# Patch tower with top-magnitude masking, attention and top-two expert routing

A Trainium2 kernel in raw Bass, and a series of changes to it. Each change is traced through the code, then its result is given.

Each engine runs its own instruction stream, and named semaphores order them: an instruction raises one on completion and a consumer waits for a count. After the convolution tower, `select` finds a magnitude threshold per row, and the vector engine masks `Z` in place before the tensor engine transposes it for the QKV products. Attention runs image by image as a pipeline over the tensor, scalar and vector engines, with buffers such as `qk_b`, `p_sb`, `v_b` and `o_b` doubled by image parity and the values and outputs passing through DRAM scratch. The attention output is masked by a second `select` and projected into `H`. Eight experts are then streamed through two weight slots, and `route` gives each token the weights of its two best experts.

## The inputs

The reference program's inputs, by name, type and shape:

~~~text
x: float32 [16, 3, 128, 128]
cls_tok: float32 [1, 1, 192]
L0_tok_pl_w: float32 [192, 3, 16, 16]
L0_tok_pl_b: float32 [192]
L0_tok_pl_dw: float32 [192, 1, 3, 3]
L0_tok_pl_pw: float32 [192, 192, 1, 1]
L0_tok_pl_pwb: float32 [192]
L0_tok_pg_w1: float32 [192, 768, 1, 1]
L0_tok_pg_b1: float32 [192]
L0_tok_pg_dw: float32 [192, 1, 3, 3]
L0_tok_pg_pw: float32 [192, 192, 1, 1]
L0_tok_pg_pwb: float32 [192]
L0_tok_pg_w2: float32 [192, 192, 1, 1]
L0_tok_pg_b2: float32 [192]
L0_tok_alpha: float32 [1, 192, 1, 1]
L0_tok_f1_dw: float32 [192, 1, 3, 3]
L0_tok_f1_pw: float32 [192, 192, 1, 1]
L0_tok_f1_pwb: float32 [192]
L0_tok_f2_dw: float32 [192, 1, 3, 3]
L0_tok_f2_pw: float32 [192, 192, 1, 1]
L0_tok_f2_pwb: float32 [192]
L0_tok_f3_dw: float32 [192, 1, 3, 3]
L0_tok_f3_pw: float32 [192, 192, 1, 1]
L0_tok_f3_pwb: float32 [192]
L0_tok_ln_g: float32 [192]
L0_tok_ln_b: float32 [192]
L0_tok_cls: float32 [1, 1, 192]
L0_attn_gamma: float32 [192]
L0_attn_beta: float32 [192]
L0_attn_w_qkv: float32 [2304, 192]
L0_attn_w_out: float32 [192, 768]
L0_attn_b_out: float32 [192]
L0_attn_sparsity: float32 []
L0_ffn_router_w: float32 [8, 192]
L0_ffn_Wg: float32 [8, 768, 192]
L0_ffn_Wu: float32 [8, 768, 192]
L0_ffn_Wd: float32 [8, 192, 768]
~~~

## The kernel

This version passes the check below. Parts that the changes do not touch are left out, as marked.

~~~python
from contextlib import ExitStack
import concourse.bass as bass
from concourse import mybir
F32 = mybir.dt.float32
F32R = mybir.dt.float32r
BF16 = mybir.dt.bfloat16
I32 = mybir.dt.int32
U32 = mybir.dt.uint32
ALU = mybir.AluOpType
ACT = mybir.ActivationFunctionType
AX = mybir.AxisListType
B, C, IMG, PATCH = 16, 3, 128, 16
G = IMG // PATCH
S = G * G
D = 192
HD = D // 2
NP_ = B * S
NT = NP_ + 2 * B
BH = B // 2
HALF = NP_ // 2
KC = C * PATCH * PATCH // 128
HEADS, DH = 12, 64
INNER = HEADS * DH
KEYS = S + 2
TT = 9
E, HID = 8, 4 * D
HC = HID // 128
EPS = 1e-5
PASSES = 5
ROWS = [128] * 8 + [NT - NP_]
ACT_TILES = (7, 5)
EARLY = 6
DVE_ROWS = 6
# ... lines 34 to 38 left out
V_TILES = [0, 1, 2, 3, 8, 4, 5, 6, 7]
V_FIRST = 5
BLOCKS = [(0, 3, 384), (3, 3, 384), (6, 3, NT - 768)]
def build_tower(nc, patches, plw, w1t, haar, ident_d, vecs_d, dws_d, pws_d, rows_d, sparsity, wqkv_d, wout_d,
                router_d, iota_d, wgu_d, wd_d, out):
    ctx = ExitStack()
    with ctx:
        o_scr = nc.dram_tensor("o_scratch", (NT, INNER), F32, kind="Internal").ap()
        v_scr = nc.dram_tensor("v_scratch", (NT, HEADS * (DH + 1)), F32, kind="Internal").ap()
        plan = {}
        def place(zone, name, shape, dt):
            n = 1
            for k in shape[1:]:
                n *= k
            n *= 2 if dt == BF16 else 4
            at = (plan[zone] + 31) // 32 * 32
            plan[zone] = at + n
            assert plan[zone] <= FREE1, (name, plan[zone])
            return nc.alloc_sbuf_tensor_at(name, list(shape), dt, offset=at)
        def sem(name):
            return ctx.enter_context(nc.semaphore(name))
        def due(v):
            return not (isinstance(v, int) and v <= 0)
        plan["kept"] = FREE0
# ... lines 63 to 65 left out
        H = place("kept", "H", [128, TT, D], F32)
# ... lines 67 to 70 left out
        router_l = place("kept", "router_l", [128, E], F32R)
        below = place("kept", "below", [128, 2, INNER], F32)
        iota = place("kept", "iota", [128, E], F32)
        gate = place("kept", "gate", [HD, 4, 2], F32)
        bn = place("kept", "bn", [128, TT, 6], F32)
        mv = place("kept", "mv", [128, TT, 2], F32)
        rstd = place("kept", "rstd", [128, 4, TT], F32)
        wsum = place("kept", "wsum", [128, 2, 96], F32)
        wabs = place("kept", "wabs", [128, 2], F32)
        wscale = place("kept", "wscale", [128, 8], F32)
        qrank = place("kept", "qrank", [128, 7], F32)
        thr = place("kept", "thr", [128, TT], I32)
        cand = place("kept", "cand", [128, TT], I32)
# ... lines 84 to 127 left out
        Z = place("att", "Z", [128, TT, 256], F32)
        AB = place("att", "AB", [128, TT, D], F32)
        XH = place("att", "XH", [128, 2, NT], F32R)
        XL = place("att", "XL", [128, NT], F32R)
        QKT = place("att", "QKT", [128, 12, NT], F32)
        qk_b = [place("att", f"qk_b{r}", [128, 12, KEYS], F32) for r in range(2)]
        v_b = [place("att", f"v_b{r}", [KEYS, HEADS, DH + 1], F32) for r in range(2)]
        s_sb = place("att", "s_sb", [KEYS, HEADS, KEYS], F32)
        p_sb = [place("att", f"p_sb{r}", [KEYS, HEADS, KEYS], F32) for r in range(2)]
        pT_sb = [place("att", f"pT_sb{r}", [KEYS, HEADS, KEYS], F32) for r in range(2)]
        o_b = [place("att", f"o_b{r}", [KEYS, HEADS, DH], F32) for r in range(2)]
        mx = place("att", "mx", [KEYS, 4, HEADS], F32)
        plan["values"] = plan["att"]
        vt = place("values", "vt", [128, TT, HEADS, DH + 1], F32)
        O = place("att", "O", [128, TT, INNER], F32)
        plan["out"] = W0
        OA = place("out", "OA", [128, TT, INNER], F32)
        OH = place("out", "OH", [128, HC, NT], F32R)
        OL = place("out", "OL", [128, HC, NT], F32R)
        assert plan["out"] <= plan["att"] - TT * INNER * 4
        O_AT = plan["att"] - TT * INNER * 4
# ... lines 149 to 169 left out
        PS = ctx.enter_context(nc.psum_tensor("PS", [128, 8, 512], F32))
# ... lines 171 to 212 left out
        JOBS = [("loc", 0), ("loc", 1), ("g", 0), (PW_PL, 0), ("g", 1), (PW_PG, 0), (PW_G2, 0), (PW_PL, 1), (PW_PG, 1),
                (PW_G2, 1), (PW_F1, 0), (PW_F1, 1), (PW_F2, 0), (PW_F2, 1), (PW_F3, 0), (PW_F3, 1)]
        DWS = [(DW_PL, 0), (DW_PL, 1), (DW_PG, 0), (DW_PG, 1), (DW_F1, 0), (DW_F1, 1), (DW_F2, 0), (DW_F2, 1), (DW_F3, 0),
# ... lines 216 to 245 left out
        def _(sp):
            sp.dma_start(haar_sb[:], haar).then_inc(l_fold, 16)
            sp.dma_start(w1_sb[:], w1t).then_inc(l_fold, 16)
            sp.dma_start(plw_sb[:], plw).then_inc(l_plw, 16)
            for h in range(2):
                for k in range(0, KC, 2):
                    c = slice(h * HALF, (h + 1) * HALF)
                    sp.dma_start(patch[:, k:k + 2, c], patches[:, k:k + 2, c]).then_inc(l_patch[h][k // 2], 16)
            def store_o(b, r):
                sp.wait_ge(o_ready, b + 1)
                sp.dma_start(o_scr[patch_rows(b), :], o_b[r][0:S].rearrange("p h d -> p (h d)")).then_inc(o_stored[r], 16)
                sp.dma_start(o_scr[NP_:NT, :].rearrange("(k b) n -> k b n", k=2)[:, bass.ts(b, 1), :],
                             o_b[r][S:KEYS].rearrange("p h d -> p (h d)").unsqueeze(1)).then_inc(o_stored[r], 16)
            def load_v(b, r):
                if due(b - 1):
                    sp.wait_ge(pv_done, b - 1)
                sp.dma_start(v_b[r][0:S].rearrange("p h d -> p (h d)"), v_scr[patch_rows(b), :]).then_inc(v_loaded[r], 16)
                sp.dma_start(v_b[r][S:KEYS].rearrange("p h d -> p (h d)").unsqueeze(1),
                             v_scr[NP_:NT, :].rearrange("(k b) n -> k b n", k=2)[:, bass.ts(b, 1), :]).then_inc(v_loaded[r], 16)
            for i, t in enumerate(V_TILES):
                sp.wait_ge(qkv_copied_a, i + 1)
                sp.wait_ge(qkv_copied_d, i + 1)
                sp.dma_start(v_scr[t * 128:t * 128 + ROWS[t], :], vt[0:ROWS[t], t].rearrange("p h d -> p (h d)"))\
                  .then_inc(v_stored[i // V_FIRST], 16)
            sp.wait_ge(v_stored[0], 16 * V_FIRST)
            load_v(0, 0)
            load_v(1, 1)
            sp.wait_ge(v_stored[1], 16 * (TT - V_FIRST))
            for half in range(2):
                with sp.Fori(half * (BH // 2), (half + 1) * (BH // 2) - half) as j:
                    for r in range(2):
                        store_o(2 * j + r, r)
                        load_v(2 * j + 2 + r, r)
                if half:
                    store_o(B - 2, 0)
                    store_o(B - 1, 1)
                sp.wait_ge(o_stored[0], 16 * BH * (half + 1))
                sp.wait_ge(o_stored[1], 16 * BH * (half + 1))
                for t in range(4 * half, 4 * half + 4 + half):
                    sp.dma_start(O[0:ROWS[t], t, :], o_scr[t * 128:t * 128 + ROWS[t], :]).then_inc(l_o[t], 16)
            def load_expert(e):
                if due(3 * e):
                    sp.wait_ge(w_lo, 3 * e)
                sp.dma_start(raw_a[:], wgu_d[bass.ts(e, 1), 0:128, :].rearrange("e p n -> (e p) n")).then_inc(l_exp, 16)
                for half in range(2):
                    sp.dma_start(raw_b[64 * half:64 * half + 64, :],
                                 wgu_d[bass.ts(e, 1), 128:D, :].rearrange("e p n -> (e p) n")).then_inc(l_exp, 16)
                sp.dma_start(raw_d[:], wd_d[bass.ts(e, 1)].rearrange("e p c n -> (e p) c n")).then_inc(l_exp, 16)
            load_expert(0)
            with sp.Fori(1, E) as e:
                load_expert(e)
            sp.wait_ge(down_added, E * TT)
            for b in range(B):
                h, i = b // BH, b % BH
                sp.dma_start(out[b, 2:KEYS, :].rearrange("(t s) d -> s t d", t=4), H[i::BH, 4 * h:4 * h + 4, :])\
                    .then_inc(stored, 16)
            for k in range(2):
                sp.dma_start(out[:, k, :], H[16 * k:16 * k + 16, 8, :]).then_inc(stored, 16)
            sp.wait_ge(stored, 18 * 16)
        @block.gpsimd
        def _(pool):
            pool.dma_start(ident[:], ident_d).then_inc(l_ident, 16)
            pool.memset(padA[:], 0.0).then_inc(pads_zero, 1)
            pool.memset(padB[:], 0.0).then_inc(pads_zero, 1)
            pool.memset(H[:, 8, :], 0.0).then_inc(h8_zero, 1)
            pool.dma_start(rows[:], rows_d[0:6, :].partition_broadcast(128)).then_inc(l_rows, 16)
            pool.dma_start(qrank[:, 0:1], sparsity.partition_broadcast(128)).then_inc(l_small, 16)
            pool.dma_start(iota[:], iota_d).then_inc(l_small, 16)
            pool.dma_start(router[:, 0, :], router_d[0:128, :]).then_inc(l_small, 16)
            for half in range(2):
                pool.dma_start(router[64 * half:64 * half + 64, 1, :], router_d[128:D, :]).then_inc(l_small, 16)
            pool.wait_ge(h8_zero, 1)
            for k in range(2):
                pool.dma_start(H[16 * k:16 * k + 16, 8, :], rows_d[CLS0 + k, :].partition_broadcast(16)).then_inc(l_cls, 16)
            for n in range(10):
                for tap in range(1, 9):
                    pool.wait_ge(product_done, 18 * n + 2 * tap + 2)
                    if due(8 * n + tap - 1):
                        pool.wait_ge(sum_done, 8 * n + tap - 1)
                    f, h = DWS[n]
                    dst = dw_out[f][:, :, h * HALF + DVE_ROWS * G * BH:(h + 1) * HALF]
                    pool.tensor_tensor(dst, dst, products[:, tap - 1], ALU.add).then_inc(sum_done, 1)
            def rests(e, r):
                pool.wait_ge(w_hi, 3 * (e + 1))
                if not (isinstance(e, int) and e < 2):
                    if due(TT * (e - 1)):
                        pool.wait_ge(down_done, TT * (e - 1))
                pool.tensor_tensor(Wl[r][:], raw_a[:], Wh[r].bitcast(F32)[:], ALU.subtract).then_inc(w_lo, 1)
                pool.wait_ge(w_lo, 3 * e + 1)
                pool.tensor_tensor(Wm[r][64:128, :], raw_b[64:128, :], Wm[r].bitcast(F32)[64:128, :],
                                   ALU.subtract).then_inc(w_lo, 1)
                pool.wait_ge(w_lo, 3 * e + 2)
                pool.tensor_tensor(Dhl[r][:, :, D:2 * D], raw_d[:], Dhl[r].bitcast(F32)[:, :, 0:D], ALU.subtract).then_inc(w_lo, 1)
            rests(0, 0)
            rests(1, 1)
            with pool.Fori(1, E // 2) as j:
                rests(2 * j, 0)
                rests(2 * j + 1, 1)
        @block.scalar
        def _(act):
            act.dma_start(vecs[:], vecs_d).then_inc(l_vecs, 16)
            act.dma_start(dws[:], dws_d).then_inc(l_dws, 16)
            act.dma_start(wq_raw[:, 0, :], wqkv_d[0:128, :]).then_inc(l_wqkv, 16)
            for half in range(2):
# ... lines 350 to 355 left out
            for pc in range(2):
                act.activation(wf_sb[:, pc:pc + 3:2, :],
                               PS[:, 4 + 2 * pc, 0:2 * D].rearrange("p (c d) -> p c d", c=2), ACT.Copy).then_inc(fold_copied, 1)
                act.activation(wf_sb[:, 4 + pc, :], PS[:, 5 + 2 * pc, 0:D], ACT.Copy).then_inc(fold_copied, 1)
            act.wait_ge(pads_zero, 2)
            def copy_job(j):
# ... lines 362 to 365 left out
                for m in range(2):
# ... lines 367 to 383 left out
                    else:
                        ins = act.activation(t1[:, m, c], ps, ACT.Relu, bias=bias)
                ins.then_inc(job_copied, 1)
            def products_of(n, first=0, last=9):
                f, h = DWS[n]
                act.wait_ge(job_copied, job(source[f], h))
                if f in (DW_F1, DW_F3):
                    act.wait_ge(mix_done, 2 * h + (2 if f == DW_F1 else 6))
                if f in last_use:
                    act.wait_ge(job_done, job(last_use[f], h))
                for tap in range(first, last):
                    if n and tap:
                        act.wait_ge(sum_done, 8 * (n - 1) + tap)
                    for m in range(2):
                        dst, src, w = tap_args(n, tap, m, DVE_ROWS, G)
                        if tap:
                            dst = products[:, tap - 1, m, :].rearrange("p (y n) -> p y n", y=G - DVE_ROWS)
                        act.activation(dst, src, ACT.Copy, scale=w).then_inc(product_done, 1)
            act.wait_ge(l_dws, 16)
            for step in ("c0", "p0", "c1", "p1", "c2", "p2", "c3", "c4", "a3", "c5", "b3", "c6", "c7",
# ... lines 404 to 410 left out
            def sqrt(n):
                if due(n):
                    act.wait_ge(var_ready, n)
                act.activation(rstd[:, 1, :], rstd[:, 0, :], ACT.Sqrt).then_inc(std_ready, 1)
            for n in range(3):
                sqrt(n + 1)
            act.wait_ge(abs_in, 1)
            act.wait_ge(asum_set, 1)
            for t in range(TT):
                act.activation(AB[0:ROWS[t], t, :], Z[0:ROWS[t], t, 0:D], ACT.Abs,
                               accum_out=asum[0:ROWS[t], t:t + 1]).then_inc(abs_done, 1)
            def sign_counts(which, mag, n):
                for p in range(PASSES - 1):
                    act.wait_ge(lev_ready[which], p + 1)
                    for t in range(ACT_TILES[which], TT):
                        i = p * (TT - ACT_TILES[which]) + t - ACT_TILES[which]
                        if i >= 2:
                            act.wait_ge(signs_done[which], i - 1)
                        act.activation(act_junk[0:ROWS[t], i % 2, 0:n], mag[0:ROWS[t], t, :], ACT.Sign,
                                       bias=lev[0:ROWS[t], t:t + 1], scale=-1.0,
                                       accum_out=signs[0:ROWS[t], t:t + 1]).then_inc(signs_done[which], 1)
            sign_counts(0, AB, D)
            for n in range(6):
                g, c = n // 2, n % 2
                w = 512 if g < 2 else 32
                act.wait_ge(xT_done, n + 1)
                act.activation(XH[:, c, 512 * g:512 * g + w], PS[:, 3 * c + g, 0:w], ACT.Copy).then_inc(xh_done, 1)
            act.wait_ge(ones_set, 1)
            for i, t in enumerate(V_TILES):
                act.wait_ge(qkv_done, 2 * i + 1)
                act.activation(vt[0:ROWS[t], t, 0:6, 0:DH],
                               PS[0:ROWS[t], qkv_bank(2 * i), 0:6 * DH].rearrange("p (h d) -> p h d", h=6),
                               ACT.Copy).then_inc(qkv_copied_a, 1)
            for q in range(0, 36, 2):
                act.wait_ge(qkv_done, 2 * TT + q + 1)
                act.activation(QKT[:, q // 3, 352 * (q % 3):352 * (q % 3) + 352], PS[:, qkv_bank(2 * TT + q), 0:352],
                               ACT.Copy).then_inc(qkv_copied_a, 1)
            def copy_pT(b, r):
                act.wait_ge(pT_done, b + 1)
                if due(b - 1):
                    act.wait_ge(pv_done, b - 1)
                act.activation(pT_sb[r][:].rearrange("p (k h) n -> p k h n", k=2),
                               PS[0:KEYS, 4:6, 0:6 * KEYS].rearrange("p k (h n) -> p k h n", h=6),
                               ACT.Copy).then_inc(pT_copied, 1)
            def exp(b, r):
                act.wait_ge(shifted, b + 1)
                if due(b - 1):
                    act.wait_ge(pT_done, b - 1)
                act.activation(p_sb[r][:], s_sb[:], ACT.Exp, scale=wscale[0:KEYS, 4:5]).then_inc(exp_done, 1)
            exp(0, 0)
            copy_pT(0, 0)
            exp(1, 1)
            def magnitudes(tiles):
                for t in tiles:
                    act.wait_ge(l_o[t], 16)
                    act.activation(OA[0:ROWS[t], t, :], O[0:ROWS[t], t, :], ACT.Abs,
                                   accum_out=asum[0:ROWS[t], t:t + 1]).then_inc(abs_done, 1)
            def act_images(j):
                for k in range(2):
                    copy_pT(2 * j + (k - 1), 1 - k)
                    exp(2 * j + k, k)
            act_images(1)
            for first, end in ((2, EARLY), (EARLY, B // 2)):
                with act.Fori(first, end) as j:
                    act_images(j)
                if end == EARLY:
                    magnitudes(range(4))
            copy_pT(B - 1, 1)
            def highs(e, r):
                act.wait_ge(l_exp, 64 * (e + 1))
                if not (isinstance(e, int) and e < 2):
                    if due(TT * (e - 1)):
                        act.wait_ge(down_done, TT * (e - 1))
                act.activation(Wh[r][:], raw_a[:], ACT.Copy).then_inc(w_hi, 1)
                act.activation(Wm[r][:], raw_b[:], ACT.Copy).then_inc(w_hi, 1)
                act.activation(Dhl[r][:, :, 0:D], raw_d[:], ACT.Copy).then_inc(w_hi, 1)
            magnitudes(range(4, TT))
            sign_counts(1, OA, INNER)
            highs(0, 0)
            for t in range(TT):
                act.wait_ge(oT_done, t + 1)
                act.activation(OH[:, :, t * 128:t * 128 + ROWS[t]].rearrange("p (k c) n -> p k c n", k=2),
                               PS[:, 2 * (t % 3):2 * (t % 3) + 2, 0:384].rearrange("p k (c n) -> p k c n", c=3)[:, :, :, 0:ROWS[t]],
                               ACT.Copy).then_inc(oh_done, 1)
            sqrt(4)
            for t in range(TT):
                act.wait_ge(xfT_done, t + 1)
                act.activation(XFh[:, :, t * 128:t * 128 + ROWS[t]],
                               PS[:, t % 4, 0:256].rearrange("p (c n) -> p c n", c=2)[:, :, 0:ROWS[t]],
                               ACT.Copy).then_inc(xfh_done, 1)
            for n in range(3):
                act.wait_ge(lgT_done, n + 1)
                act.activation(lgT[:, 352 * n:352 * n + 352], PS[0:E, 5 + n, 0:352], ACT.Copy).then_inc(lgT_copied, 1)
            def act_block(e2, k):
                n, w = k % 3, BLOCKS[k % 3][2]
                for m in range(HC + 1):
                    if m < HC:
                        i = 6 * k + m
                        act.wait_ge(gu_done, 36 * e2 + i + 1)
                        if due(36 * e2 + i - 1):
                            act.wait_ge(hp_done, 36 * e2 + i - 1)
                        act.activation(sg[m % 2][:, 0:w], PS[:, 2 * (i % 3), 0:w], ACT.Silu).then_inc(silu_done, 1)
                    if m > 0:
                        i = 6 * k + m - 1
                        act.wait_ge(hp_done, 36 * e2 + i + 1)
                        if k >= 2 or not isinstance(e2, int):
                            if due(18 * e2 + 3 * (k - 1)):
                                act.wait_ge(down_done, 18 * e2 + 3 * (k - 1))
                        act.activation(hH[k % 2][:, m - 1, 0:w], hp[(m - 1) % 2][:, 0:w], ACT.Copy).then_inc(hh_done, 1)
            for k in range(6):
                act_block(0, k)
                if k == 0:
                    act.wait_ge(diff_ready, 1)
                    act.activation(topw[:, 1, :], topw[:, 0, :], ACT.Exp).then_inc(exp2_done, 1)
                    highs(1, 1)
                if k == 4:
                    highs(2, 0)
            with act.Fori(1, E // 2 - 1) as e2:
                for k in range(6):
                    act_block(e2, k)
                    if k == 0:
                        highs(2 * e2 + 1, 1)
                    if k == 4:
                        highs(2 * e2 + 2, 0)
            for k in range(6):
                act_block(E // 2 - 1, k)
                if k == 0:
                    highs(E - 1, 1)
        @block.tensor
        def _(pe):
            pe.wait_ge(l_fold, 32)
            for pc in range(2):
                for bank, c0, n in ((4 + 2 * pc, 0, 2 * D), (5 + 2 * pc, 2 * D, D)):
                    for k in range(2):
# ... lines 545 to 548 left out
            for j, (kind, h) in enumerate(JOBS):
# ... lines 550 to 588 left out
                if j == 0:
# ... lines 590 to 592 left out
                    pe.matmul(PS[:, 7, 1:2], ones[:, :], wabs[:, 1:2], start=True, stop=True).then_inc(wmean_ready, 1)
            def sum_far(which):
                pe.wait_ge(far_ready, which + 1)
                pe.matmul(PS[:, 0, 0:1], ones[:], far[:], start=True, stop=True).then_inc(far_summed, 1)
            sum_far(0)
            pe.wait_ge(l_ident, 16)
            for g in range(3):
                for c in range(2):
                    for t in range(4 * g, min(4 * g + 4, TT)):
                        pe.wait_ge(masked1, TT + t + 1)
                        tr = pe.transpose(PS[:, 3 * c + g, (t % 4) * 128:(t % 4) * 128 + ROWS[t]],
                                          Z[0:ROWS[t], t, c * 128:c * 128 + 128], ident[0:ROWS[t], 0:ROWS[t]])
                    tr.then_inc(xT_done, 1)
            pe.wait_ge(xh_done, 6)
            pe.wait_ge(xl_done, 6)
            for i in range(2 * TT + 36):
                if due((i - 8) // 2 + 1):
                    pe.wait_ge(qkv_copied_a if i % 2 == 0 else qkv_copied_d, (i - 8) // 2 + 1)
                if i < 2 * TT:
                    t, k = V_TILES[i // 2], i % 2
# ... lines 613 to 627 left out
            def scores(b, r):
                pe.wait_ge(qkb_ready, b + 1)
                if due(b - 1):
                    pe.wait_ge(shifted, b - 1)
                for h in range(HEADS):
                    p = 64 * (h % 2)
                    mm = pe.matmul(PS[0:KEYS, 2 * r + h % 2, (h // 2) * KEYS:(h // 2 + 1) * KEYS],
                                   qk_b[r][p:p + 64, h // 2, :], qk_b[r][p:p + 64, 6 + h // 2, :],
                                   start=True, stop=True)
                mm.then_inc(scores_done, 1)
            def transposed(b, r):
                pe.wait_ge(exp_done, b + 1)
                if due(b):
                    pe.wait_ge(pT_copied, b)
                for h in range(HEADS):
                    tr = pe.transpose(PS[0:KEYS, 4 + h // 6, (h % 6) * KEYS:(h % 6 + 1) * KEYS], p_sb[r][:, h, :],
                                      ident[0:KEYS, 0:KEYS])
                tr.then_inc(pT_done, 1)
            def weighted(b, r):
                pe.wait_ge(pT_copied, b + 1)
                pe.wait_ge(v_loaded[r], 16 * (b - r) + 32)
                if due(b):
                    pe.wait_ge(o_ready, b)
                for h in range(HEADS):
                    mm = pe.matmul(PS[0:KEYS, 6 + h // 6, (h % 6) * (DH + 1):(h % 6 + 1) * (DH + 1)], pT_sb[r][:, slot(h), :],
                                   v_b[r][:, h, :], start=True, stop=True)
                mm.then_inc(pv_done, 1)
            pe.wait_ge(qkv_copied_a, TT + 18)
            pe.wait_ge(qkv_copied_d, TT + 18)
            scores(0, 0)
            scores(1, 1)
            transposed(0, 0)
            def pe_images(j):
                for k in range(2):
                    scores(2 * j + k, k)
                    transposed(2 * j + (k - 1), 1 - k)
                    weighted(2 * j + (k - 2), k)
            pe_images(1)
            with pe.Fori(2, B // 2) as j:
                pe_images(j)
            transposed(B - 1, 1)
            weighted(B - 2, 0)
            weighted(B - 1, 1)
            pe.wait_ge(o_ready, B)
            def turn_o(t):
                pe.wait_ge(masked2, t + 1)
                if due(t - 2):
                    pe.wait_ge(ol_done, t - 2)
                for c in range(HC):
                    tr = pe.transpose(PS[:, 2 * (t % 3) + c // 3, (c % 3) * 128:(c % 3) * 128 + ROWS[t]],
                                      O[0:ROWS[t], t, 128 * c:128 * c + 128], ident[0:ROWS[t], 0:ROWS[t]])
                tr.then_inc(oT_done, 1)
            def project(t):
                pe.wait_ge(oh_done, t + 1)
# ... lines 682 to 775 left out
        def _(dve):
            count = [0]
            def link(*steps):
                for ins in steps:
                    count[0] += 1
                    ins.then_inc(dve_done, 1)
                dve.wait_ge(dve_done, count[0])
# ... lines 783 to 896 left out
            def count_all(step, base, mag, n, level, tiles=TT):
# ... lines 898 to 902 left out
                dve.wait_ge(step, base + tiles)
            def select_by_bits(step, mag, n, k):
                dve.memset(thr[:], 0).then_inc(step, 1)
                dve.memset(bitf[:], float(1 << 30)).then_inc(step, 1)
                dve.wait_ge(step, 2)
                with dve.Fori(0, 31) as i:
                    base = 14 * i + 2
                    dve.tensor_copy(biti[:], bitf[:]).then_inc(step, 1)
                    dve.wait_ge(step, base + 1)
                    dve.tensor_tensor(cand[:], thr[:], biti[:], ALU.bitwise_or).then_inc(step, 1)
                    dve.wait_ge(step, base + 2)
                    count_all(step, base + 2, mag, n, cand.bitcast(F32))
                    dve.scalar_tensor_tensor(hitb[:], cnt[:], qrank[:, k:k + 1], bitf[:], ALU.is_gt, ALU.mult).then_inc(step, 1)
                    dve.wait_ge(step, base + 12)
                    dve.tensor_tensor(thr[:], thr[:], hitb[:], ALU.bitwise_or).then_inc(step, 1)
                    dve.tensor_scalar(bitf[:], bitf[:], 0.5, None, ALU.mult).then_inc(step, 1)
                    dve.wait_ge(step, base + 14)
            def select(which, mag, n, k, start, slope):
                link(dve.tensor_scalar(inv[:], asum[:], 1.0 / (n * n * slope), None, ALU.mult))
                dve.tensor_scalar(lev[:], asum[:], qrank[:, 0:1], start / n, ALU.mult, ALU.mult)\
                   .then_inc(lev_ready[which], 1)
                dve.wait_ge(lev_ready[which], 1)
                far_, step, moved, square, fit, weight, near, top = (work[:, i] for i in range(8))
                a = ACT_TILES[which]
                for p in range(PASSES):
                    e, before = err[:, p % 2], err[:, (p + 1) % 2]
                    if p < PASSES - 1:
                        count_all(count_done[which][p], 0, mag, n, lev, a)
                        dve.wait_ge(signs_done[which], (p + 1) * (TT - a))
                        link(dve.tensor_scalar(e[:, 0:a], cnt[:, 0:a], qrank[:, 2 + k:3 + k], None, ALU.subtract),
                             dve.tensor_scalar(e[:, a:TT], signs[:, a:TT], -0.5, qrank[:, 4 + k:5 + k], ALU.mult, ALU.add))
                    else:
                        count_all(count_done[which][p], 0, mag, n, lev)
                        link(dve.tensor_scalar(e, cnt[:], qrank[:, 2 + k:3 + k], None, ALU.subtract))
                        link(dve.tensor_tensor(square, e, e, ALU.mult))
                        link(dve.tensor_scalar(far_, square, 16.0, None, ALU.is_ge))
                        break
                    if p == 0:
                        link(dve.tensor_tensor(square, e, e, ALU.mult),
                             dve.tensor_tensor(near, e, inv[:], ALU.mult))
                        link(dve.scalar_tensor_tensor(step, square, 16.0, near, ALU.is_ge, ALU.mult))
                    else:
                        link(dve.tensor_tensor(square, e, e, ALU.mult),
                             dve.tensor_tensor(moved, before, e, ALU.subtract))
                        link(dve.scalar_tensor_tensor(near, square, 16.0, e, ALU.is_ge, ALU.mult),
                             dve.tensor_tensor(fit, step, moved, ALU.mult),
                             dve.tensor_tensor(weight, moved, moved, ALU.mult))
                        link(dve.scalar_tensor_tensor(fit, inv[:], 30.0, fit, ALU.mult, ALU.add),
                             dve.tensor_scalar(weight, weight, 30.0, None, ALU.add))
                        link(dve.reciprocal(weight, weight),
                             dve.tensor_tensor(top, fit, near, ALU.mult))
                        link(dve.tensor_tensor(inv[:], fit, weight, ALU.mult),
                             dve.tensor_tensor(step, top, weight, ALU.mult))
                    dve.tensor_tensor(lev[:], lev[:], step, ALU.add).then_inc(lev_ready[which], 1)
                    dve.wait_ge(lev_ready[which], p + 2)
                link(dve.memset(work[32:64, 0, 8:9], 0.0))
                link(dve.memset(work[64:128, 0, 8:9], 0.0))
                dve.tensor_reduce(far[:, 0:1], work[:, 0], AX.X, ALU.add).then_inc(far_ready, 1)
                for t in range(TT):
                    p = ROWS[t]
                    dve.scalar_tensor_tensor(below[0:p, t % 2, 0:n], mag[0:p, t, :], lev[0:p, t:t + 1], mag[0:p, t, :],
                                             ALU.is_lt, ALU.mult).then_inc(below_done, 1)
                    dve.wait_ge(below_done, 2 * TT * which + 2 * t + 1)
                    dve.max(top8[0:p, t, :], below[0:p, t % 2, 0:n]).then_inc(below_done, 1)
                    dve.wait_ge(below_done, 2 * TT * which + 2 * t + 2)
                link(dve.tensor_scalar(work[:, 1], cnt[:], qrank[:, k:k + 1], -1.0, ALU.subtract, ALU.mult))
                link(dve.tensor_tensor(pick[:], iota[:].unsqueeze(1).to_broadcast([128, TT, 8]),
                                       work[:, 1].unsqueeze(2).to_broadcast([128, TT, 8]), ALU.is_gt))
                link(dve.scalar_tensor_tensor(pick[:].rearrange("p t e -> p (t e)"), pick[:].rearrange("p t e -> p (t e)"),
                                              3e38, top8[:].rearrange("p t e -> p (t e)"), ALU.mult, ALU.add))
                link(dve.tensor_reduce(thr.bitcast(F32)[:], pick[:], AX.X, ALU.min))
                dve.wait_ge(far_summed, which + 1)
                link(dve.tensor_copy(far_i[0:1, :], PS[0:1, 0, 0:1]))
                left = dve.value_load(far_i[0:1, 0:1], min_val=0, max_val=NT)
                with dve.If(left > 0):
                    select_by_bits(bit_step[which], mag, n, k)
            dve.wait_ge(abs_done, TT)
            select(0, AB, D, 1, 1.43, 0.566)
            for dst, src in ((slice(D, 256), slice(128, D)), (slice(0, D), slice(0, D))):
                if dst.start == 0:
                    dve.wait_ge(masked1, TT)
                for t in range(TT):
                    p = ROWS[t]
                    dve.scalar_tensor_tensor(Z[0:p, t, dst], AB[0:p, t, src], thr.bitcast(F32)[0:p, t:t + 1],
                                             Z[0:p, t, src], ALU.is_ge, ALU.mult).then_inc(masked1, 1)
            for n in range(6):
                g, c = n // 2, n % 2
                w = 512 if g < 2 else 32
                cs = slice(512 * g, 512 * g + w)
# ... lines 992 to 1011 left out
            def qk_copies(b, r):
                if due(b - 1):
                    dve.wait_ge(scores_done, b - 1)
                a, c = batch_cols(QKT, b)
                dve.tensor_copy(qk_b[r][:, :, 0:S], a)
                dve.tensor_copy(qk_b[r][:, :, S:KEYS].unsqueeze(3), c).then_inc(qkb_ready, 1)
            def shift(b, r):
                dve.wait_ge(scores_done, b + 1)
                sc = PS[0:KEYS, 2 * r:2 * r + 2, 0:6 * KEYS].rearrange("p k (h n) -> p k h n", h=6)
                m = mx[:, r, :].rearrange("p (k h) -> p k h", k=2)
                if due(b - 1):
                    dve.wait_ge(shifted, b - 1)
                dve.tensor_reduce(m, sc, AX.X, ALU.max).then_inc(max_done, 1)
                dve.wait_ge(max_done, b + 1)
                if due(b):
                    dve.wait_ge(exp_done, b)
                dve.tensor_tensor(s_sb[:].rearrange("p (k h) n -> p k h n", k=2), sc,
                                  m.unsqueeze(3).to_broadcast([KEYS, 2, 6, KEYS]), ALU.subtract).then_inc(shifted, 1)
            def normalize(b, r):
                dve.wait_ge(pv_done, b + 1)
                pv = PS[0:KEYS, 6:8, 0:6 * (DH + 1)].rearrange("p k (h d) -> p k h d", h=6)
                rc = mx[:, 2 + r, :].rearrange("p (k h) -> p k h", k=2)
                if due(b - 1):
                    dve.wait_ge(o_ready, b - 1)
                dve.reciprocal(rc.unsqueeze(3), pv[:, :, :, DH:DH + 1]).then_inc(recip_done, 1)
                dve.wait_ge(recip_done, b + 1)
                if not (isinstance(b, int) and b < 2):
                    if due(16 * b - 16 * r):
                        dve.wait_ge(o_stored[r], 16 * b - 16 * r)
                dve.tensor_tensor(o_b[r][:].rearrange("p (k h) d -> p k h d", k=2), pv[:, :, :, 0:DH],
                                  rc.unsqueeze(3).to_broadcast([KEYS, 2, 6, DH]), ALU.mult).then_inc(o_ready, 1)
            qk_copies(0, 0)
            qk_copies(1, 1)
            shift(0, 0)
            qk_copies(2, 0)
            shift(1, 1)
            def dve_images(j):
                for k in range(2):
                    if k:
                        qk_copies(2 * j + 2, 0)
                    else:
                        qk_copies(2 * j + 1, 1)
                    shift(2 * j + k, k)
                    normalize(2 * j + (k - 2), k)
            dve_images(1)
            with dve.Fori(2, B // 2 - 1) as j:
                dve_images(j)
            qk_copies(B - 1, 1)
            shift(B - 2, 0)
            normalize(B - 4, 0)
            shift(B - 1, 1)
            normalize(B - 3, 1)
            normalize(B - 2, 0)
            normalize(B - 1, 1)
            dve.wait_ge(abs_done, 2 * TT)
            select(1, OA, INNER, 2, 1.74, 0.489)
            for t in range(TT):
                p = ROWS[t]
                dve.scalar_tensor_tensor(O[0:p, t, :], OA[0:p, t, :], thr.bitcast(F32)[0:p, t:t + 1], O[0:p, t, :],
                                         ALU.is_ge, ALU.mult).then_inc(masked2, 1)
            def rest_o(t):
                dve.wait_ge(oh_done, t + 1)
                cs = slice(t * 128, t * 128 + ROWS[t])
                dve.tensor_tensor(OL[:, :, cs].rearrange("p (k c) n -> p k c n", k=2),
                                  PS[:, 2 * (t % 3):2 * (t % 3) + 2, 0:384].rearrange("p k (c n) -> p k c n", c=3)[:, :, :, 0:ROWS[t]],
                                  OH.bitcast(F32)[:, :, cs].rearrange("p (k c) n -> p k c n", k=2),
                                  ALU.subtract).then_inc(ol_done, 1)
            def add_projection(t):
                p = ROWS[t]
                dve.wait_ge(proj_done, t + 1)
                dve.scalar_tensor_tensor(H[0:p, t, :], PS[0:p, 6 + t % 2, 0:D], wscale[0:p, 5:6], H[0:p, t, :],
                                         ALU.mult, ALU.add).then_inc(proj_added, 1)
            rest_o(0)
            for t in range(TT):
                if t + 1 < TT:
                    rest_o(t + 1)
                add_projection(t)
            dve.wait_ge(proj_added, TT)
            norm(H, X6, TT)
            dve.tensor_copy(X6[:, :, D:256], X6[:, :, 128:D]).then_inc(x6_ready, 1)
            for t in range(TT):
                dve.wait_ge(xfh_done, t + 1)
                cs = slice(t * 128, t * 128 + ROWS[t])
                dve.tensor_tensor(XFl[:, :, cs], PS[:, t % 4, 0:256].rearrange("p (c n) -> p c n", c=2)[:, :, 0:ROWS[t]],
                                  XFh.bitcast(F32)[:, :, cs], ALU.subtract).then_inc(xfl_done, 1)
            def hidden(e2, k):
                w = BLOCKS[k % 3][2]
                for m in range(HC + 1):
                    if m < HC:
                        i = 6 * k + m
                        dve.wait_ge(silu_done, 36 * e2 + i + 1)
                        if not (isinstance(e2, int) and e2 == 0 and i < 2):
                            if due(36 * e2 + i - 1):
                                dve.wait_ge(hl_done, 36 * e2 + i - 1)
                        dve.tensor_tensor(hp[m % 2][:, 0:w], sg[m % 2][:, 0:w], PS[:, 2 * (i % 3) + 1, 0:w],
                                          ALU.mult).then_inc(hp_done, 1)
                    if m > 0:
                        i = 6 * k + m - 1
                        dve.wait_ge(hh_done, 36 * e2 + i + 1)
                        dve.tensor_tensor(hL[k % 2][:, m - 1, 0:w], hp[(m - 1) % 2][:, 0:w],
                                          hH[k % 2].bitcast(F32)[:, m - 1, 0:w], ALU.subtract).then_inc(hl_done, 1)
            def add_down(e2, k):
                n = k % 3
                for i in range(3):
                    t = BLOCKS[n][0] + i
                    d = 3 * k + i
                    p = ROWS[t]
                    dve.wait_ge(down_done, 18 * e2 + d + 1)
                    if due(18 * e2 + d - 8 if d >= 8 or not isinstance(e2, int) else 0):
                        dve.wait_ge(down_added, 18 * e2 + d - 8 if d >= 8 or not isinstance(e2, int) else 0)
                    w = wE[0:p, t, k // 3:k // 3 + 1] if isinstance(e2, int) else wE[0:p, t, bass.ts(e2 * 2 + k // 3, 1)]
                    if isinstance(e2, int):
# ... lines 1124 to 1129 left out
            def route():
# ... lines 1131 to 1140 left out
                link(ins)
                dve.tensor_tensor(topw[:, 0, :], top8[:, :, 1], top8[:, :, 0], ALU.subtract).then_inc(diff_ready, 1)
                link(dve.tensor_copy(idxf[:], idx8[:, :, 0:2]))
                dve.wait_ge(exp2_done, 1)
                link(dve.tensor_scalar(topw[:, 2, :], topw[:, 1, :], 1.0, None, ALU.add))
                link(dve.reciprocal(topw[:, 2, :], topw[:, 2, :]))
                link(dve.tensor_tensor(topw[:, 3, :], topw[:, 1, :], topw[:, 2, :], ALU.mult))
                for t in range(TT):
                    for k in range(2):
                        ins = dve.tensor_scalar(wsel[:, k, t, :], iota[:], idxf[:, t, k:k + 1], topw[:, 2 + k, t:t + 1],
                                                ALU.is_equal, ALU.mult)
                link(ins)
                link(dve.tensor_tensor(wE[:], wsel[:, 0], wsel[:, 1], ALU.add))
            def dve_pair(e2):
                hidden(e2, 0)
                if isinstance(e2, int):
                    route()
                for k in range(1, 6):
                    hidden(e2, k)
                    add_down(e2, k - 1)
                add_down(e2, 5)
# ... lines 1162 to 1173 left out
def kernel(**inputs):
# ... lines 1175 to 1187 left out
    arrays = {
# ... lines 1189 to 1202 left out
        "iota": c(np.tile(np.arange(E, dtype=np.float32), (128, 1))),
# ... lines 1204 to 1207 left out
    args = [nc.dram_tensor(k, v.shape, mybir.dt.from_np(v.dtype), kind="ExternalInput").ap() for k, v in arrays.items()]
    args.append(nc.dram_tensor("out", (B, KEYS, D), F32, kind="ExternalOutput").ap())
# ... lines 1210 to 1213 left out
~~~

## The check

Each version is built for the chip and then run in the instruction-level simulator with its race detector on. The run must end, and the outputs must be finite and agree with the reference within bounds. A version can fail by a data race (a PSUM bank conflict among them), a semaphore race, a deadlock, NaN or inf, wrong values, a read of memory that it has not written, or a refusal by the build. The simulator fills memory that was never written with NaN and refuses most reads of bytes that still belong to an earlier tile.

## Change 1, to the kernel above

~~~diff
--- before.py
+++ after.py
@@ -465,14 +465,11 @@
                     act.wait_ge(l_o[t], 16)
                     act.activation(OA[0:ROWS[t], t, :], O[0:ROWS[t], t, :], ACT.Abs,
                                    accum_out=asum[0:ROWS[t], t:t + 1]).then_inc(abs_done, 1)
-            def act_images(j):
-                for k in range(2):
-                    copy_pT(2 * j + (k - 1), 1 - k)
-                    exp(2 * j + k, k)
-            act_images(1)
-            for first, end in ((2, EARLY), (EARLY, B // 2)):
+            for first, end in ((1, EARLY), (EARLY, B // 2)):
                 with act.Fori(first, end) as j:
-                    act_images(j)
+                    for k in range(2):
+                        copy_pT(2 * j + (k - 1), 1 - k)
+                        exp(2 * j + k, k)
                 if end == EARLY:
                     magnitudes(range(4))
             copy_pT(B - 1, 1)
@@ -599,7 +596,7 @@
             for g in range(3):
                 for c in range(2):
                     for t in range(4 * g, min(4 * g + 4, TT)):
-                        pe.wait_ge(masked1, TT + t + 1)
+                        pe.wait_ge(masked1, 2 * t + 2)
                         tr = pe.transpose(PS[:, 3 * c + g, (t % 4) * 128:(t % 4) * 128 + ROWS[t]],
                                           Z[0:ROWS[t], t, c * 128:c * 128 + 128], ident[0:ROWS[t], 0:ROWS[t]])
                     tr.then_inc(xT_done, 1)
~~~

The scalar engine's peeled first pass of `act_images` is folded into an `act.Fori` that starts at 1, and the tensor engine's wait before transposing `Z` becomes `masked1` at `2 * t + 2`. Two things are to be checked: whether every wait of `copy_pT` and `exp` is right when `j` is a register equal to 1, and whether `masked1` at `2 * t + 2` implies that both masked column ranges of `Z` tile `t` are written.

With `j` equal to 1, `copy_pT(2 * j + (k - 1), 1 - k)` serves images 1 and 2 and `exp(2 * j + k, k)` serves images 2 and 3. A register makes `due` true, so `copy_pT` of image 1 gains a wait on `pv_done` at 0, which always holds. The other values are `pT_done` 2 and 3 and `pv_done` 1 for the copies, then `shifted` 3 and 4 and `pT_done` 1 and 2 for the exponentials, exactly what the integer 1 gives. The trips are 1 to 5, then 6 and 7. This place is right.

`masked1` is raised by two passes over nine tiles. The first writes `slice(D, 256)` of every tile and ends at 9. After `dve.wait_ge(masked1, TT)` the second writes `slice(0, D)`, with counts 10 to 18. For `t` = 0 the new wait is 2, which the first pass meets at its second tile. The tensor engine then reads columns 0 to 127 of tile 0, while the second pass overwrites columns 0 to 191 of that tile waiting only for the vector engine's own count of 9. Read and write race, and unmasked values can reach `XH`.

Verdict: it fails with a data race.

Result: the version failed with a data race.

~~~text
RaceCondition: Single-core race (core 0)
WRITE(Z_111) without proper synchronization with prior op READ(Z_111) which is PE instruction #116, but this WRITE is only synchronized with PE instructions through #115.
Prior Instruction I-2274 :  PE Matmult wait:S[masked1]>=2 out=[dt.float32@PS_set:[[4096, 128], [1, 128]]] in=[dt.float32@ident_49_set:[[128, 128], [1, 128]], dt.float32@Z_111_set:[[2304, 128], [1, 128]]] start_tensor_calc=True stop_tensor_calc=True is_transpose=True tile_size=(128, 128) tile_position=(0, 0) 
[cut]
~~~

## Change 2, to the kernel above

This one passes the check and is taken as given; a later change starts from it.

~~~diff
--- before.py
+++ after.py
@@ -325,22 +325,28 @@
                     f, h = DWS[n]
                     dst = dw_out[f][:, :, h * HALF + DVE_ROWS * G * BH:(h + 1) * HALF]
                     pool.tensor_tensor(dst, dst, products[:, tap - 1], ALU.add).then_inc(sum_done, 1)
-            def rests(e, r):
+            def split(e, r):
+                if not isinstance(e, int) or e >= 2:
+                    pool.wait_ge(down_done, TT * (e - 1))
+                if isinstance(e, int) and e == 1:
+                    pool.wait_ge(oT_done, TT)
+                if not isinstance(e, int) or e >= 1:
+                    pool.wait_ge(l_exp, 64 * (e + 1))
+                    pool.tensor_copy(Wh[r][:], raw_a[:]).then_inc(w_hi, 1)
+                    pool.tensor_copy(Wm[r][:], raw_b[:]).then_inc(w_hi, 1)
+                    pool.tensor_copy(Dhl[r][:, :, 0:D], raw_d[:]).then_inc(w_hi, 1)
                 pool.wait_ge(w_hi, 3 * (e + 1))
-                if not (isinstance(e, int) and e < 2):
-                    if due(TT * (e - 1)):
-                        pool.wait_ge(down_done, TT * (e - 1))
                 pool.tensor_tensor(Wl[r][:], raw_a[:], Wh[r].bitcast(F32)[:], ALU.subtract).then_inc(w_lo, 1)
                 pool.wait_ge(w_lo, 3 * e + 1)
                 pool.tensor_tensor(Wm[r][64:128, :], raw_b[64:128, :], Wm[r].bitcast(F32)[64:128, :],
                                    ALU.subtract).then_inc(w_lo, 1)
                 pool.wait_ge(w_lo, 3 * e + 2)
                 pool.tensor_tensor(Dhl[r][:, :, D:2 * D], raw_d[:], Dhl[r].bitcast(F32)[:, :, 0:D], ALU.subtract).then_inc(w_lo, 1)
-            rests(0, 0)
-            rests(1, 1)
+            split(0, 0)
+            split(1, 1)
             with pool.Fori(1, E // 2) as j:
-                rests(2 * j, 0)
-                rests(2 * j + 1, 1)
+                split(2 * j, 0)
+                split(2 * j + 1, 1)
         @block.scalar
         def _(act):
             act.dma_start(vecs[:], vecs_d).then_inc(l_vecs, 16)
@@ -476,17 +482,12 @@
                 if end == EARLY:
                     magnitudes(range(4))
             copy_pT(B - 1, 1)
-            def highs(e, r):
-                act.wait_ge(l_exp, 64 * (e + 1))
-                if not (isinstance(e, int) and e < 2):
-                    if due(TT * (e - 1)):
-                        act.wait_ge(down_done, TT * (e - 1))
-                act.activation(Wh[r][:], raw_a[:], ACT.Copy).then_inc(w_hi, 1)
-                act.activation(Wm[r][:], raw_b[:], ACT.Copy).then_inc(w_hi, 1)
-                act.activation(Dhl[r][:, :, 0:D], raw_d[:], ACT.Copy).then_inc(w_hi, 1)
             magnitudes(range(4, TT))
             sign_counts(1, OA, INNER)
-            highs(0, 0)
+            act.wait_ge(l_exp, 64)
+            act.activation(Wh[0][:], raw_a[:], ACT.Copy).then_inc(w_hi, 1)
+            act.activation(Wm[0][:], raw_b[:], ACT.Copy).then_inc(w_hi, 1)
+            act.activation(Dhl[0][:, :, 0:D], raw_d[:], ACT.Copy).then_inc(w_hi, 1)
             for t in range(TT):
                 act.wait_ge(oT_done, t + 1)
                 act.activation(OH[:, :, t * 128:t * 128 + ROWS[t]].rearrange("p (k c) n -> p k c n", k=2),
@@ -522,20 +523,9 @@
                 if k == 0:
                     act.wait_ge(diff_ready, 1)
                     act.activation(topw[:, 1, :], topw[:, 0, :], ACT.Exp).then_inc(exp2_done, 1)
-                    highs(1, 1)
-                if k == 4:
-                    highs(2, 0)
-            with act.Fori(1, E // 2 - 1) as e2:
+            with act.Fori(1, E // 2) as e2:
                 for k in range(6):
                     act_block(e2, k)
-                    if k == 0:
-                        highs(2 * e2 + 1, 1)
-                    if k == 4:
-                        highs(2 * e2 + 2, 0)
-            for k in range(6):
-                act_block(E // 2 - 1, k)
-                if k == 0:
-                    highs(E - 1, 1)
         @block.tensor
         def _(pe):
             pe.wait_ge(l_fold, 32)
@@ -1065,7 +1055,7 @@
             normalize(B - 1, 1)
             dve.wait_ge(abs_done, 2 * TT)
             select(1, OA, INNER, 2, 1.74, 0.489)
-            for t in range(TT):
+            def mask_o(t):
                 p = ROWS[t]
                 dve.scalar_tensor_tensor(O[0:p, t, :], OA[0:p, t, :], thr.bitcast(F32)[0:p, t:t + 1], O[0:p, t, :],
                                          ALU.is_ge, ALU.mult).then_inc(masked2, 1)
@@ -1081,11 +1071,15 @@
                 dve.wait_ge(proj_done, t + 1)
                 dve.scalar_tensor_tensor(H[0:p, t, :], PS[0:p, 6 + t % 2, 0:D], wscale[0:p, 5:6], H[0:p, t, :],
                                          ALU.mult, ALU.add).then_inc(proj_added, 1)
-            rest_o(0)
-            for t in range(TT):
-                if t + 1 < TT:
-                    rest_o(t + 1)
-                add_projection(t)
+            mask_o(0)
+            mask_o(1)
+            for t in range(TT + 1):
+                if t + 2 < TT:
+                    mask_o(t + 2)
+                if t < TT:
+                    rest_o(t)
+                if t > 0:
+                    add_projection(t - 1)
             dve.wait_ge(proj_added, TT)
             norm(H, X6, TT)
             dve.tensor_copy(X6[:, :, D:256], X6[:, :, 128:D]).then_inc(x6_ready, 1)
@@ -1145,11 +1139,11 @@
                 link(dve.tensor_scalar(topw[:, 2, :], topw[:, 1, :], 1.0, None, ALU.add))
                 link(dve.reciprocal(topw[:, 2, :], topw[:, 2, :]))
                 link(dve.tensor_tensor(topw[:, 3, :], topw[:, 1, :], topw[:, 2, :], ALU.mult))
-                for t in range(TT):
-                    for k in range(2):
-                        ins = dve.tensor_scalar(wsel[:, k, t, :], iota[:], idxf[:, t, k:k + 1], topw[:, 2 + k, t:t + 1],
-                                                ALU.is_equal, ALU.mult)
-                link(ins)
+                every = iota[:].unsqueeze(1).to_broadcast([128, TT, E])
+                link(*[dve.tensor_tensor(wsel[:, k], every, idxf[:, :, k].unsqueeze(2).to_broadcast([128, TT, E]), ALU.is_equal)
+                       for k in range(2)])
+                link(*[dve.tensor_tensor(wsel[:, k], wsel[:, k], topw[:, 2 + k, :].unsqueeze(2).to_broadcast([128, TT, E]),
+                                         ALU.mult) for k in range(2)])
                 link(dve.tensor_tensor(wE[:], wsel[:, 0], wsel[:, 1], ALU.add))
             def dve_pair(e2):
                 hidden(e2, 0)
~~~

## Change 3, to the kernel above

~~~diff
--- before.py
+++ after.py
@@ -657,14 +657,11 @@
             scores(0, 0)
             scores(1, 1)
             transposed(0, 0)
-            def pe_images(j):
+            with pe.Fori(1, B // 2) as j:
                 for k in range(2):
                     scores(2 * j + k, k)
                     transposed(2 * j + (k - 1), 1 - k)
                     weighted(2 * j + (k - 2), k)
-            pe_images(1)
-            with pe.Fori(2, B // 2) as j:
-                pe_images(j)
             transposed(B - 1, 1)
             weighted(B - 2, 0)
             weighted(B - 1, 1)
@@ -1018,9 +1015,7 @@
             def shift(b, r):
                 dve.wait_ge(scores_done, b + 1)
                 sc = PS[0:KEYS, 2 * r:2 * r + 2, 0:6 * KEYS].rearrange("p k (h n) -> p k h n", h=6)
-                m = mx[:, r, :].rearrange("p (k h) -> p k h", k=2)
-                if due(b - 1):
-                    dve.wait_ge(shifted, b - 1)
+                m = mx[:, 0, :].rearrange("p (k h) -> p k h", k=2)
                 dve.tensor_reduce(m, sc, AX.X, ALU.max).then_inc(max_done, 1)
                 dve.wait_ge(max_done, b + 1)
                 if due(b):
~~~

The tensor engine's peeled first pass of `pe_images` joins a `pe.Fori` from 1, and `shift` uses the single row `mx[:, 0, :]` without its wait on `shifted`. Two things are to be checked: whether each `tensor_reduce` into `mx[:, 0, :]` is ordered after the previous image's subtraction that reads it, and whether the waits in `scores`, `transposed` and `weighted` are right at register `j` equal to 1.

`shift(0, 0)` ends with the subtraction that reads `m` and raises `shifted` to 1. The two copies of `qk_copies(2, 0)` follow, then `shift(1, 1)`, whose `tensor_reduce` writes the same `mx[:, 0, :]` after waiting for `scores_done` at 2. `scores(1, 1)` waits for no `shifted`, since `due(0)` is false; in general `scores(b, r)` waits for `b - 1`, which covers images up to `b - 2`. The wait on `exp_done` at `b`, which would imply the subtraction of image `b - 1`, comes after the reduce. Image 1's maxima therefore overwrite a row whose reader is not known to have finished. The Trainium skill's page "VectorE: DVE Perf Modes" measures stale data for a read after a write with no operation in between; this is a write after a read with two copies in between, so no page shows harm on a chip, but the race detector's rule is broken.

At register `j` equal to 1, `scores` waits for `qkb_ready` 3 and 4 and `shifted` 1 and 2, `transposed` for `exp_done` 2 and 3 and `pT_copied` 1 and 2, and `weighted` for `pT_copied` 1 and 2, `v_loaded` 32 and `o_ready` 0 and 1. These are right; the race on `mx` remains.

Verdict: it fails with a data race.

Result: the version failed with a data race.

~~~text
RaceCondition: Single-core race (core 0)
WRITE(mx_127) without proper synchronization with prior op READ(mx_127) which is DVE instruction #507, but this WRITE is only synchronized with DVE instructions through #506.
Prior Instruction I-5379 : DVE TensorTensor wait:S[max_done]>=1 out=[dt.float32@s_sb_120_set:[[792, 66], [1, 792]]] in=[dt.float32@PS_set:[[4096, 66], [512, 2], [1, 396]], dt.float32@mx_127_set:[[48, 66], [1, 12], [0, 66]]] op=AluOpType.subtract  update:S[shifted]++1
Current Instruction I-5384 : DVE TensorReduce wait:S[scores_done]>=2 out=[dt.float32@mx_127_set:[[48, 66], [1, 12]]] in=[dt.float32@PS_set+1024:[[4096, 66], [512, 2], [66, 6], [1, 66]]] op=AluOpType.max axis=AxisListType.X  update:S[max_done]++1
~~~

## Change 4, to the kernel above

~~~diff
--- before.py
+++ after.py
@@ -136,7 +136,7 @@
         p_sb = [place("att", f"p_sb{r}", [KEYS, HEADS, KEYS], F32) for r in range(2)]
         pT_sb = [place("att", f"pT_sb{r}", [KEYS, HEADS, KEYS], F32) for r in range(2)]
         o_b = [place("att", f"o_b{r}", [KEYS, HEADS, DH], F32) for r in range(2)]
-        mx = place("att", "mx", [KEYS, 4, HEADS], F32)
+        mx = place("att", "mx", [KEYS, 2, HEADS], F32)
         plan["values"] = plan["att"]
         vt = place("values", "vt", [128, TT, HEADS, DH + 1], F32)
         O = place("att", "O", [128, TT, INNER], F32)
@@ -465,14 +465,11 @@
                     act.wait_ge(l_o[t], 16)
                     act.activation(OA[0:ROWS[t], t, :], O[0:ROWS[t], t, :], ACT.Abs,
                                    accum_out=asum[0:ROWS[t], t:t + 1]).then_inc(abs_done, 1)
-            def act_images(j):
-                for k in range(2):
-                    copy_pT(2 * j + (k - 1), 1 - k)
-                    exp(2 * j + k, k)
-            act_images(1)
-            for first, end in ((2, EARLY), (EARLY, B // 2)):
+            for first, end in ((1, EARLY), (EARLY, B // 2)):
                 with act.Fori(first, end) as j:
-                    act_images(j)
+                    for k in range(2):
+                        copy_pT(2 * j + (k - 1), 1 - k)
+                        exp(2 * j + k, k)
                 if end == EARLY:
                     magnitudes(range(4))
             copy_pT(B - 1, 1)
@@ -599,7 +596,7 @@
             for g in range(3):
                 for c in range(2):
                     for t in range(4 * g, min(4 * g + 4, TT)):
-                        pe.wait_ge(masked1, TT + t + 1)
+                        pe.wait_ge(masked1, 2 * t + 2)
                         tr = pe.transpose(PS[:, 3 * c + g, (t % 4) * 128:(t % 4) * 128 + ROWS[t]],
                                           Z[0:ROWS[t], t, c * 128:c * 128 + 128], ident[0:ROWS[t], 0:ROWS[t]])
                     tr.then_inc(xT_done, 1)
@@ -657,14 +654,11 @@
             scores(0, 0)
             scores(1, 1)
             transposed(0, 0)
-            def pe_images(j):
+            with pe.Fori(1, B // 2) as j:
                 for k in range(2):
                     scores(2 * j + k, k)
                     transposed(2 * j + (k - 1), 1 - k)
                     weighted(2 * j + (k - 2), k)
-            pe_images(1)
-            with pe.Fori(2, B // 2) as j:
-                pe_images(j)
             transposed(B - 1, 1)
             weighted(B - 2, 0)
             weighted(B - 1, 1)
@@ -978,11 +972,9 @@
                     select_by_bits(bit_step[which], mag, n, k)
             dve.wait_ge(abs_done, TT)
             select(0, AB, D, 1, 1.43, 0.566)
-            for dst, src in ((slice(D, 256), slice(128, D)), (slice(0, D), slice(0, D))):
-                if dst.start == 0:
-                    dve.wait_ge(masked1, TT)
-                for t in range(TT):
-                    p = ROWS[t]
+            for t in range(TT):
+                p = ROWS[t]
+                for dst, src in ((slice(D, 256), slice(128, D)), (slice(0, D), slice(0, D))):
                     dve.scalar_tensor_tensor(Z[0:p, t, dst], AB[0:p, t, src], thr.bitcast(F32)[0:p, t:t + 1],
                                              Z[0:p, t, src], ALU.is_ge, ALU.mult).then_inc(masked1, 1)
             for n in range(6):
@@ -1018,9 +1010,7 @@
             def shift(b, r):
                 dve.wait_ge(scores_done, b + 1)
                 sc = PS[0:KEYS, 2 * r:2 * r + 2, 0:6 * KEYS].rearrange("p k (h n) -> p k h n", h=6)
-                m = mx[:, r, :].rearrange("p (k h) -> p k h", k=2)
-                if due(b - 1):
-                    dve.wait_ge(shifted, b - 1)
+                m = mx[:, 0, :].rearrange("p (k h) -> p k h", k=2)
                 dve.tensor_reduce(m, sc, AX.X, ALU.max).then_inc(max_done, 1)
                 dve.wait_ge(max_done, b + 1)
                 if due(b):
@@ -1030,9 +1020,7 @@
             def normalize(b, r):
                 dve.wait_ge(pv_done, b + 1)
                 pv = PS[0:KEYS, 6:8, 0:6 * (DH + 1)].rearrange("p k (h d) -> p k h d", h=6)
-                rc = mx[:, 2 + r, :].rearrange("p (k h) -> p k h", k=2)
-                if due(b - 1):
-                    dve.wait_ge(o_ready, b - 1)
+                rc = mx[:, 1, :].rearrange("p (k h) -> p k h", k=2)
                 dve.reciprocal(rc.unsqueeze(3), pv[:, :, :, DH:DH + 1]).then_inc(recip_done, 1)
                 dve.wait_ge(recip_done, b + 1)
                 if not (isinstance(b, int) and b < 2):
@@ -1045,7 +1033,7 @@
             shift(0, 0)
             qk_copies(2, 0)
             shift(1, 1)
-            def dve_images(j):
+            with dve.Fori(1, B // 2 - 1) as j:
                 for k in range(2):
                     if k:
                         qk_copies(2 * j + 2, 0)
@@ -1053,9 +1041,6 @@
                         qk_copies(2 * j + 1, 1)
                     shift(2 * j + k, k)
                     normalize(2 * j + (k - 2), k)
-            dve_images(1)
-            with dve.Fori(2, B // 2 - 1) as j:
-                dve_images(j)
             qk_copies(B - 1, 1)
             shift(B - 2, 0)
             normalize(B - 4, 0)
~~~

Three peeled passes join their loops, `mx` shrinks to two rows with two waits removed, and `Z` is masked tile by tile under a `masked1` wait of `2 * t + 2`. Two things are to be checked: whether the in-place write of `Z` columns `0:D` is ordered after the same tile's read of columns `128:D`, and whether each `mx` row is rewritten only after the previous image's reader has finished.

For each tile two operations stand back to back. The first reads `Z` columns 128 to 191 and writes 192 to 255. The second writes `slice(0, D)`, columns 0 to 191, which include the first one's input. The `dve.wait_ge(masked1, TT)` between the passes is removed, so already at tile 0 the second writes while the first's read is not known to be complete: a write-after-read race on `Z`. The count itself is right, since tile `t` makes increments `2 * t + 1` and `2 * t + 2`. Both stand in one in-order queue and no page shows harm on a chip from this order, but the detector's rule asks for a wait.

In `mx`, the reciprocal of image `b` waits for `pv_done` at `b + 1`, and `weighted` of that image waited for `o_ready` at `b`, so row 1's earlier reader has finished. The reduce into row 0 waits for `scores_done` at `b + 1`, and `scores` waited for `shifted` only up to `b - 1`; at images 1 and 2, with no `normalize` in between, image `b - 1` may still be subtracting. That second race starts at image 1, but masking precedes attention, so `Z` is met first.

Verdict: it fails with a data race.

Result: the version failed with a data race.

~~~text
RaceCondition: Single-core race (core 0)
WRITE(Z_111) without proper synchronization with prior op READ(Z_111) which is DVE instruction #449, but this WRITE is only synchronized with DVE instructions through #448.
Prior Instruction I-5269 : DVE TensorScalarPtr out=[dt.float32@Z_111_set+192:[[2304, 128], [1, 64]]] in=[dt.float32@AB_112_set+128:[[1728, 128], [1, 64]], dt.float32@thr_68_set:[[9, 128], [1, 1]], dt.float32@Z_111_set+128:[[2304, 128], [1, 64]]] op0=AluOpType.is_ge reverse0=False op1=AluOpType.mult reverse1=False apply_transpose=False is_tensor_scalar_addr=False is_scalar_tensor_tensor=True is_tensor_tensor_scan=False negate_second_output=False  update:S[masked1]++1
[cut]
~~~

## Change 5, on top of change 2

~~~diff
--- before.py
+++ after.py
@@ -948,13 +948,22 @@
                 link(dve.memset(work[32:64, 0, 8:9], 0.0))
                 link(dve.memset(work[64:128, 0, 8:9], 0.0))
                 dve.tensor_reduce(far[:, 0:1], work[:, 0], AX.X, ALU.add).then_inc(far_ready, 1)
-                for t in range(TT):
-                    p = ROWS[t]
-                    dve.scalar_tensor_tensor(below[0:p, t % 2, 0:n], mag[0:p, t, :], lev[0:p, t:t + 1], mag[0:p, t, :],
-                                             ALU.is_lt, ALU.mult).then_inc(below_done, 1)
-                    dve.wait_ge(below_done, 2 * TT * which + 2 * t + 1)
-                    dve.max(top8[0:p, t, :], below[0:p, t % 2, 0:n]).then_inc(below_done, 1)
-                    dve.wait_ge(below_done, 2 * TT * which + 2 * t + 2)
+                b0 = 2 * TT * which
+                for t in range(TT + 1):
+                    if t < TT:
+                        p = ROWS[t]
+                        if t >= 2:
+                            dve.wait_ge(below_done, b0 + 2 * t - 1)
+                        dve.scalar_tensor_tensor(below[0:p, t % 2, 0:n], mag[0:p, t, :], lev[0:p, t:t + 1], mag[0:p, t, :],
+                                                 ALU.is_lt, ALU.mult).then_inc(below_done, 1)
+                    if t > 0:
+                        p = ROWS[t - 1]
+                        if t < TT:
+                            dve.wait_ge(below_done, b0 + max(2 * t - 2, 1))
+                        else:
+                            dve.wait_ge(below_done, b0 + 2 * TT - 2)
+                        dve.max(top8[0:p, t - 1, :], below[0:p, (t - 1) % 2, 0:n]).then_inc(below_done, 1)
+                dve.wait_ge(below_done, b0 + 2 * TT)
                 link(dve.tensor_scalar(work[:, 1], cnt[:], qrank[:, k:k + 1], -1.0, ALU.subtract, ALU.mult))
                 link(dve.tensor_tensor(pick[:], iota[:].unsqueeze(1).to_broadcast([128, TT, 8]),
                                        work[:, 1].unsqueeze(2).to_broadcast([128, TT, 8]), ALU.is_gt))
~~~

The loop in `select` that fills `below` and takes `dve.max` is software-pipelined, so the fill for tile `t` is issued before the max of tile `t - 1`. Two things are to be checked: whether each wait before `dve.max` implies that the fill of tile `t - 1` is complete, and whether each fill from `t = 2` on waits for the max that last read its `below` slot.

Counted from `b0`, fill 0 makes increment 1 and fill 1 makes 2; for `t` from 2 to 8 fill `t` makes `2 * t`, and for `t` from 1 to 8 max `t - 1` makes `2 * t + 1`. Before max 0 the wait is `max(2 * t - 2, 1)`, which is 1. Fills 0 and 1 are then issued, and the Trainium skill's page "PSUM — Partial Sum Buffer" states that the vector engine's queue is strict FIFO, so increment 1 belongs to fill 0. For `t` from 2 to 8 the wait is `2 * t - 2`, the number of fill `t - 1`. At `t` = 9 it is 16, the number of fill 8; max 8 is the eighteenth.

Fill `t` reuses slot `t % 2`, last read by max `t - 2`, which is increment `2 * t - 1`. The fill waits for exactly that value, and only `2 * t - 1` increments have been issued by then: `t` fills and `t - 1` maxima. All of them are therefore complete. The closing wait at `b0 + 2 * TT`, 18, covers every max before `top8` is read, and it leaves 18 as the base that `which` = 1 expects.

Verdict: it passes the check.

Result: the version passed the check.
